# Decoder layer: two Mamba scans, decay memory, cross-attention, routed experts

A Trainium2 kernel in raw Bass, and a series of changes to it. Each change is traced through the code, then its result is given.

The kernel loops over the batch with one instruction stream per engine, ordered only by counting semaphores. In each Mamba block the scan runs in units, one per state `s` and half of the sequence: the scalar engine writes `bcol` and `da`, the pool forms `g`, the tensor engine transposes `g` into `psD`, the vector engine scans it into `h`, and `h` is transposed into `psA` and summed into `yT`. The unit semaphores `g_ready`, `dbu_full`, `scanned`, `hT_full` and `summed` start with a credit of one unit, so a wait can name the unit that last used a buffer. After the two blocks come a decay memory, cross-attention and layer norms, and the sync engine stores each batch element's result `x2_out` to `x2_dram`. Once all are stored, `x2` is loaded back for the routed experts and the final norm.

## The inputs

The reference program's inputs, by name, type and shape:

~~~text
x: float32 [4, 1024, 256]
ctx_768: float32 [4, 64, 192]
mask_BxS2_bf1: bool [4, 64]
L0_attn_norm1_w: float32 [256]
L0_attn_norm2_w: float32 [256]
L0_attn_in_proj_w: float32 [1024, 256]
L0_attn_in_proj_b: float32 [1024]
L0_attn_conv_w: float32 [512, 1, 4]
L0_attn_conv_b: float32 [512]
L0_attn_x_proj_w: float32 [96, 512]
L0_attn_dt_proj_w: float32 [512, 64]
L0_attn_dt_proj_b: float32 [512]
L0_attn_A_log: float32 [512, 16]
L0_attn_D_ssm: float32 [512]
L0_attn_out_proj_w: float32 [256, 512]
L0_attn_out_proj_b: float32 [256]
L0_attn_proj_write_w: float32 [256, 256]
L0_attn_proj_read_w: float32 [256, 256]
L0_attn_decay: float32 []
L0_xattn_Wq: float32 [256, 256]
L0_xattn_Wk: float32 [192, 256]
L0_xattn_Wv: float32 [192, 256]
L0_xattn_Wo: float32 [256, 256]
L0_ffn_Wg: float32 [256, 8]
L0_ffn_bg: float32 [8]
L0_ffn_W1: float32 [8, 256, 1024]
L0_ffn_b1: float32 [8, 1024]
L0_ffn_W2: float32 [8, 1024, 256]
L0_ffn_b2: float32 [8, 256]
L0_ffn_gamma: float32 [256]
L0_ffn_beta: float32 [256]
~~~

## The kernel

This version passes the check below. Parts that the changes do not touch are left out, as marked.

~~~python
from contextlib import ExitStack
import numpy as np
import concourse.bass as bass
from concourse import mybir
ALU = mybir.AluOpType
ACT = mybir.ActivationFunctionType
AX = mybir.AxisListType
F32 = mybir.dt.float32
I32 = mybir.dt.int32
U32 = mybir.dt.uint32
U8 = mybir.dt.uint8
P = 128
EPS = 1e-5
ALPHA = 0.1
MASKED = -1.0e30
SMALL_E = 2.0 ** -7
SHRINK = 2.0 ** -40
VAR_LIMIT = float(np.finfo(np.float32).max) * SHRINK ** 2
RING = 4
BANK = 512
def offsets(stages):
    at, first = 0, {}
    for name, count in stages:
        first[name] = at
        at += count
    return first, at
def decoder_layer(nc, x, ctxT, ctx_mask, norm1_w, norm2_w, in_wT, in_b, conv_w, conv_b, xp_wT, dt_wT, dt_b,
                  A_log, D_ssm, out_wT, out_b, write_wT, read_wT, decay, Wq, Wk, Wv, Wo,
                  Wg, bg, W1, b1, W2, b2, gamma, beta, out):
    B, T, D = x.shape
    DI = out_wT.shape[0]
    NS = A_log.shape[2]
    R = dt_wT.shape[0]
    TAPS = conv_w.shape[2]
    CD, M = ctxT.shape[1], ctxT.shape[2]
    HEADS = 16
    HD = D // HEADS
    E = Wg.shape[1]
    HID = W1.shape[2]
    TT = T // P
    KD = D // P
    KI = DI // P
    HALF = T // 2
    JT = HALF // P
    KH = HID // P
    CH = B * T // BANK
    NT = B * T // P
    CP = CD // 2
    VW = HD + 1
    assert HALF == BANK and M * 8 == BANK and KI * P == BANK
    MAMBA_A = [("xnT", 2 * KD), ("in", 4 * KI), ("rank", 2), ("bc", 2), ("uT", TT)]
    MAMBA_D = [("z", 2 * KI), ("y", 2 * KI), ("mo", TT // 2)]
    SEQ_A = [(f"{n}{m}", c) for m in range(2) for n, c in MAMBA_A] + [
        ("oT", 2 * KD), ("v", TT // 2), ("rT", 2 * KD),
        ("xaT", 2 * KD), ("qT", 2 * KD), ("probs", 3 * TT)]
    MEM_S = [(i, h) for i in range(TT) for h in range(2) if (h + 1) * JT > i]
    SEQ_D = [(f"{n}{m}", c) for m in range(2) for n, c in MAMBA_D] + [
        ("mem", len(MEM_S)), ("rp", TT // 2), ("score", 3 * TT), ("wo", TT // 2)]
    OFF_A, PER_A = offsets(SEQ_A)
    OFF_D, PER_D = offsets(SEQ_D)
    SETUP_D = 4
    assert PER_A % RING == 0 and PER_D % RING == 0 and all(v % RING == 0 for v in
           (OFF_A["uT1"], OFF_A["oT"], OFF_D["mem"]))
    def job_a(b, stage, j):
        return b * PER_A + (OFF_A[stage] + j)
    def job_d(b, stage, j):
        return b * PER_D + (SETUP_D + OFF_D[stage] + j)
    def bank_a(stage, j):
        return (OFF_A[stage] + j) % RING
    def bank_d(stage, j):
        return (OFF_D[stage] + j) % RING
    END_A, END_D = B * PER_A, SETUP_D + B * PER_D
    OFF_FA, PRE_FA = offsets([("x2T", KD * CH), ("combT", NT // 4)])
    OFF_FD, PRE_FD = offsets([("logits", 4), ("b2", NT // 2)])
    with ExitStack() as ctx:
        def sb(name, shape, dt=F32):
            return ctx.enter_context(nc.sbuf_tensor(name, shape, dt))
        def sem(name):
            return ctx.enter_context(nc.semaphore(name))
        psA = ctx.enter_context(nc.psum_tensor("psA", [P, RING, BANK], F32))
        psD = ctx.enter_context(nc.psum_tensor("psD", [P, RING, BANK], F32))
        x2_dram = nc.dram_tensor("x2_dram", (NT, P, D), F32, kind="Internal").ap()
# ... lines 83 to 115 left out
        bc = sb("bc", [P, TT, 2 * NS])
        bcol = sb("bcol", [P, 2, JT])
        mx = sb("mx", [P, 2, 8])
        rsum = sb("rsum", [P, HEADS])
        WORDS = 41100
        arena = sb("arena", [P, WORDS])
        at = [0]
        def carve(n):
            at[0] += n
            assert at[0] <= WORDS, at
            return arena[:, at[0] - n:at[0]]
        xin = carve(TT * D).rearrange("p (t d) -> p t d", d=D)
        x1 = carve(TT * D).rearrange("p (t d) -> p t d", d=D)
        base = carve(TT * D).rearrange("p (t d) -> p t d", d=D)
        g_flat = carve(2 * JT * DI)
        g = g_flat.rearrange("p (u j d) -> p u j d", u=2, j=JT)
        xn = g_flat[:, 0:TT * D].rearrange("p (t d) -> p t d", d=D)
        rank_sb = g_flat[0:R, 0:T]
# ... lines 134 to 222 left out
        bcol_ready = sem("bcol_ready")
        g_ready = sem("g_ready")
        da_ready = sem("da_ready")
        dbu_full = sem("dbu_full")
        scanned = sem("scanned")
        hT_full = sem("hT_full")
        summed = sem("summed")
        gated = sem("gated")
        xb_ready = sem("xb_ready")
        sum01 = sem("sum01")
        base_ready = sem("base_ready")
        ln_stats = sem("ln_stats")
        ln_done = sem("ln_done")
        blocks_ready = sem("blocks_ready")
        score_max = sem("score_max")
# ... lines 238 to 242 left out
        w2_loaded = [sem("w2_loaded0"), sem("w2_loaded1")]
        x2_stored = sem("x2_stored")
        x2_loaded = sem("x2_loaded")
        eps_ready = sem("eps_ready")
# ... lines 247 to 253 left out
        UNITS = 2 * NS
        def alone(engine):
            engine.sem_inc(waits_passed, 1)
        def unit(b, m, s, half):
            return b * (2 * UNITS) + s * 2 + (m * UNITS + half)
        def score_job(t, n):
            return n if t == 0 else 3 * t - 1 + n
        def out_job(t):
            return 3 * t + 4 if t + 1 < TT else 3 * TT - 1
        ROUTE_TOP = 2 * NT
        ROUTE_DIFF = ROUTE_TOP + 2
        ROUTE_ALL = ROUTE_DIFF + 5
        FIN_NORM = 3 * TT + 1
        FIN_PER = 2 * FIN_NORM + 3
# ... lines 268 to 282 left out
            (dt_b_sb[:, :], dt_b),
            (d_sb[:, :], D_ssm),
            (alog_sb[:, :, :], A_log),
            (out_b_sb[:, :], out_b.rearrange("(a n) -> a n", a=1).broadcast_to([P, D])),
            (lng[:, 0:1], decay.rearrange("(a n) -> a n", a=1).broadcast_to([P, 1])),
            (mask_u8[:, :, :], ctx_mask.rearrange("(a b) m -> a b m", a=1)),
            (wk_sb[:, :, :], Wk.rearrange("(c p) f -> p c f", p=CP)),
            (wv_sb[:, :, :], Wv.rearrange("(c p) f -> p c f", p=CP)),
            (wg_sb[:, :, :], Wg.rearrange("(k p) f -> p k f", p=P)),
            (bg_sb[:, :], bg.rearrange("(a n) -> a n", a=1).broadcast_to([P, E])),
            (b2_sb[:, :], b2),
            (gamma_sb[:, :], gamma.rearrange("(a n) -> a n", a=1).broadcast_to([P, D])),
            (beta_sb[:, :], beta.rearrange("(a n) -> a n", a=1).broadcast_to([P, D])),
            (b1_sb[:, :, :], b1),
        ] + [(ctx_sb[:, :, b, r * M:(r + 1) * M], ctxT[b].rearrange("(c p) m -> p c m", p=CP))
             for b in range(B) for r in range(2)]
        LOADED = 16 * len(loads)
        @block.sync
        def _(sp):
            sp.dma_start(xin, x[0].rearrange("(t p) d -> p t d", p=P)).then_inc(x_loaded, 16)
            for dst, src in loads:
                sp.dma_start(dst, src).then_inc(w_loaded, 16)
            def keep_x2(b):
                sp.wait_ge(ln_done, b * (2 * TT) + 2 * TT)
                sp.dma_start(x2_dram[bass.ds(b * TT, TT)].rearrange("t p d -> p t d"), x2_out).then_inc(x2_stored, 16)
            with sp.Fori(0, B - 1) as b:
                sp.wait_ge(sum01, b + 1)
                sp.dma_start(xin, x[bass.ds(b + 1, 1)].rearrange("a (t p) d -> p (a t) d", p=P))\
                  .then_inc(x_loaded, 16)
                keep_x2(b)
            keep_x2(B - 1)
            for e in range(2):
                sp.dma_start(w1_sb[:, e, :, :], W1[e].rearrange("(k p) f -> p k f", p=P)).then_inc(w1_loaded[e], 16)
                sp.dma_start(w2_sb[:, e, :, :], W2[e].rearrange("(k p) f -> p k f", p=P)).then_inc(w2_loaded[e], 16)
            sp.wait_ge(x2_stored, 16 * B)
            sp.dma_start(x2, x2_dram.rearrange("t p d -> p t d")).then_inc(x2_loaded, 16)
            with sp.Fori(1, E // 2) as pair:
                for r in range(2):
                    e = pair * 2
                    sp.wait_ge(dve_full, e * (CH * 2) + (END_D + PRE_FD + (r - 1) * CH * 2))
                    sp.dma_start(w1_sb[:, r, :, :], W1[bass.ds(e + r, 1)].rearrange("a (k p) f -> p (a k) f", p=P))\
                      .then_inc(w1_loaded[r], 16)
                    sp.dma_start(w2_sb[:, r, :, :], W2[bass.ds(e + r, 1)].rearrange("a (k p) f -> p (a k) f", p=P))\
                      .then_inc(w2_loaded[r], 16)
            out_v = out.rearrange("b (t p) d -> p (b t) d", p=P)
            for q in range(B):
                sp.wait_ge(fin_step, FIN_PER * (q + 1))
                sp.dma_start(out_v[:, q * TT:(q + 1) * TT, :], acc[:, q * TT:(q + 1) * TT, :]).then_inc(stored, 16)
            sp.wait_ge(stored, 16 * B)
        @block.gpsimd
        def _(pool):
            step = 0
            pool.memset(ident[:, :], 0.0).then_inc(consts_step, 1)
            pool.memset(ones[:, :], 1.0).then_inc(consts_ready, 1)
            pool.memset(headmask[:, :], 1.0 / float(HD) ** 0.5).then_inc(consts_step, 1)
            pool.memset(pairmask[:, :], 1.0).then_inc(consts_step, 1)
            pool.iota(iota_i, pattern=[[1, T]], base=-1, channel_multiplier=-1).then_inc(consts_ready, 1)
            pool.iota(expert_i[:, :], pattern=[[1, E]], base=0, channel_multiplier=0).then_inc(consts_ready, 1)
            pool.wait_ge(consts_step, 3)
            pool.affine_select(out=ident[:, :], in_=ident[:, :], compare_op=ALU.not_equal, fill=1.0, base=0,
                               pattern=[[-1, P]], channel_multiplier=1).then_inc(consts_ready, 1)
            pool.affine_select(out=headmask[:, :], in_=headmask[:, :], compare_op=ALU.is_ge, fill=0.0, base=0,
                               pattern=[[-HD, 8]], channel_multiplier=1).then_inc(consts_step, 1)
            pool.wait_ge(consts_step, 4)
            pool.affine_select(out=headmask[:, :], in_=headmask[:, :], compare_op=ALU.is_ge, fill=0.0, base=HD - 1,
                               pattern=[[HD, 8]], channel_multiplier=-1).then_inc(consts_ready, 1)
            pool.affine_select(out=pairmask[:, 0:1], in_=pairmask[:, 0:1], compare_op=ALU.is_ge, fill=0.0,
                               base=M - 1, pattern=[[0, 1]], channel_multiplier=-1).then_inc(consts_ready, 1)
            pool.affine_select(out=pairmask[:, 1:2], in_=pairmask[:, 1:2], compare_op=ALU.is_ge, fill=0.0,
                               base=-M, pattern=[[0, 1]], channel_multiplier=1).then_inc(consts_ready, 1)
            pool.wait_ge(act_setup, 5)
            pool.affine_select(out=strip[:, :], in_=strip[:, :], compare_op=ALU.is_ge, fill=0.0, base=-1,
                               pattern=[[1, T]], channel_multiplier=-1).then_inc(consts_ready, 1)
            pool.sem_inc(g_ready, JT)
            with pool.Fori(0, B) as b:
                for m in range(2):
                    if m == 0:
                        pool.wait_ge(ln_done, b * (2 * TT))
                        pool.wait_ge(x_loaded, b * 16 + 16)
                        pool.wait_ge(w_loaded, LOADED)
                        pool.tensor_tensor(base[:, :, :], xin[:, :, :],
                                           out_b_sb[:, :].unsqueeze(1).broadcast_to([P, TT, D]), ALU.add)\
                            .then_inc(xb_ready, 1)
                        pool.wait_ge(xb_ready, b + 1)
                    else:
                        pool.wait_ge(dve_drained, job_d(b, "mo0", TT // 2) + RING)
                        pool.tensor_tensor(base[:, :, :], xin[:, :, :], x1[:, :, :], ALU.add).then_inc(sum01, 1)
                    pool.wait_ge(dtu_ready, b * (2 * KI) + (m * KI + KI))
                    alone(pool)
                    pool.memset(yT_flat, 0.0).then_inc(y_zero, 1)
                    pool.wait_ge(act_drained, job_a(b, f"uT{m}", TT) + RING)
                    alone(pool)
                    with pool.Fori(0, NS) as s:
                        for half in range(2):
                            u = unit(b, m, s, half)
                            pool.wait_ge(bcol_ready, u + 1)
                            pool.wait_ge(dbu_full, u * KI)
                            alone(pool)
                            for j in range(JT):
                                pool.tensor_scalar(g[:, half, j, :], uT[:, half * JT + j, :], bcol[:, half, j:j + 1],
                                                   1.0, ALU.mult, ALU.mult).then_inc(g_ready, 1)
                pool.wait_ge(dve_drained, job_d(b, "mo1", TT // 2) + RING)
                pool.wait_ge(sum01, b + 1)
                pool.tensor_tensor(base[:, :, :], base[:, :, :], o2[:, :, :], ALU.add).then_inc(base_ready, 1)
                pool.wait_ge(base_ready, b * 2 + 1)
                alone(pool)
                pool.tensor_scalar(base[:, :, :], base[:, :, :], SHRINK, 1.0, ALU.mult, ALU.mult).then_inc(base_ready, 1)
        @block.scalar
        def _(act):
            act.sem_inc(act_drained, RING)
            act.wait_ge(eps_ready, 2)
            act.wait_ge(w_loaded, LOADED)
            act.activation(lng[:, 1:2], lng[:, 0:1], ACT.Abs).then_inc(act_setup, 1)
            act.activation(alog_sb[:, :, :], alog_sb[:, :, :], ACT.Exp).then_inc(act_setup, 1)
            act.wait_ge(act_setup, 2)
            act.activation(lng[:, 2:3], lng[:, 1:2], ACT.Exp, scale=-1.0).then_inc(act_setup, 1)
            act.wait_ge(act_setup, 3)
            act.activation(lng[:, 3:4], lng[:, 2:3], ACT.Ln, bias=1.0).then_inc(act_setup, 1)
            act.wait_ge(dve_setup, 4)
            act.activation(strip[:, :], strip[:, :], ACT.Exp, scale=lng[:, 5:6]).then_inc(act_setup, 1)
            def drain(job, bank, dst, width=BANK, func=ACT.Copy, **kw):
                act.wait_ge(act_full, job + 1)
                act.activation(dst, psA[:, bank, 0:width], func, **kw).then_inc(act_drained, 1)
            def turned(b, stage, dst, scale=None, shift=0):
                for j in range(2 * KD):
                    k, half = j // 2, j % 2
                    kw = {} if scale is None else {"scale": scale[:, k:k + 1]}
                    drain(job_a(b, stage, j), bank_a(stage, j),
                          dst[:, k, shift + half * HALF:shift + (half + 1) * HALF], **kw)
            def root_of(dst, src, scale, ready, eps=0):
                act.wait_ge(*ready)
                act.activation(dst, src, ACT.Sqrt, scale=scale, bias=eps_sb[:, eps:eps + 1]).then_inc(root, 1)
            def mamba(b, m):
                blk = b * 2 + m
                src = xin if m == 0 else x1
                if m == 0:
                    act.wait_ge(x_loaded, b * 16 + 16)
                    act.wait_ge(x2_stored, b * 16)
                else:
                    act.wait_ge(dve_drained, job_d(b, "mo0", TT // 2) + RING)
                for t in range(TT):
                    act.activation(xn[:, t, :], src[:, t, :], ACT.Square, accum_out=ss[:, t:t + 1]).then_inc(squares, 1)
                root_of(rt[:, :], ss[:, :], 1.0 / D, (squares, blk * TT + TT))
                turned(b, f"xnT{m}", xnT, norm_sb[:, m, :])
                act.wait_ge(pads_zero, blk + 1)
                for j in range(4 * KI):
                    f, half = j // 2, j % 2
                    if f < KI:
                        drain(job_a(b, f"in{m}", j), bank_a(f"in{m}", j),
                              pre[:, f, TAPS - 1 + half * HALF:TAPS - 1 + (half + 1) * HALF],
                              func=ACT.Identity, bias=in_b_sb[:, f:f + 1])
                    else:
                        drain(job_a(b, f"in{m}", j), bank_a(f"in{m}", j),
                              gate[:, f - KI, half * HALF:(half + 1) * HALF],
                              func=ACT.Silu, bias=in_b_sb[:, f:f + 1])
                for f in range(KI):
                    act.wait_ge(conv_step, blk * (TAPS * KI) + TAPS * (f + 1))
                    act.activation(xm[:, f, :], xm[:, f, :], ACT.Silu).then_inc(xm_ready, 1)
                for j in range(2):
                    act.wait_ge(act_full, job_a(b, f"rank{m}", j) + 1)
                    act.activation(rank_sb[:, j * HALF:(j + 1) * HALF], psA[0:R, bank_a(f"rank{m}", j), :], ACT.Copy)\
                       .then_inc(act_drained, 1)
                for j in range(2):
                    act.wait_ge(act_full, job_a(b, f"bc{m}", j) + 1)
                    act.activation(bc[:, j * JT:(j + 1) * JT, :], psA[:, bank_a(f"bc{m}", j), 0:JT * 2 * NS]
                                   .rearrange("p (t c) -> p t c", t=JT), ACT.Copy).then_inc(act_drained, 1)
                for f in range(KI):
                    act.wait_ge(dve_drained, job_d(b, f"z{m}", 2 * f + 1) + 1 + RING)
                    act.activation(soft_e[:, f, :], dt[:, f, :], ACT.Abs).then_inc(soft_step, 1)
                for f in range(KI):
                    act.wait_ge(soft_step, blk * (4 * KI) + f + 1)
                    act.activation(soft_e[:, f, :], soft_e[:, f, :], ACT.Exp, scale=-1.0).then_inc(soft_step, 1)
                for f in range(KI):
                    act.wait_ge(soft_step, blk * (4 * KI) + KI + f + 1)
                    act.activation(series[:, f, :], soft_e[:, f, :], ACT.Copy, scale=1.0 / 3.0, bias=-0.5)\
                       .then_inc(soft_step, 1)
                    act.activation(soft_ln[:, f, :], soft_e[:, f, :], ACT.Ln, bias=1.0).then_inc(soft_step, 1)
                for j in range(TT):
                    drain(job_a(b, f"uT{m}", j), bank_a(f"uT{m}", j), uT[:, j, :])
                act.wait_ge(dt_ready, blk * KI + KI)
                with act.Fori(0, NS) as s:
                    for half in range(2):
                        u = unit(b, m, s, half)
                        act.wait_ge(g_ready, u * JT)
                        act.activation(bcol[:, half, :], bc[:, half * JT:(half + 1) * JT, bass.ds(s, 1)]
                                       .rearrange("p t o -> p (t o)"), ACT.Copy).then_inc(bcol_ready, 1)
                        act.wait_ge(scanned, u * KI)
                        alone(act)
                        for f in range(KI):
                            act.activation(da[:, half, f, :], dt[:, f, half * HALF:(half + 1) * HALF], ACT.Exp,
                                           scale=negA[:, f, bass.ds(s, 1)]).then_inc(da_ready, 1)
            with act.Fori(0, B) as b:
                for m in range(2):
                    mamba(b, m)
                turned(b, "oT", oT, shift=1)
                for j in range(TT // 2):
                    drain(job_a(b, "v", j), bank_a("v", j), v_sb[:, 2 * j:2 * j + 2, :].rearrange("p t d -> p (t d)"))
                turned(b, "rT", rT)
                root_of(rt[:, :], aggr[:, :, 1], 1.0, (ln_stats, b * (4 * TT) + 2 * TT), 1)
                turned(b, "xaT", xaT)
                turned(b, "qT", qT)
                def exps(t):
                    for n in range(2):
                        act.wait_ge(dve_drained, job_d(b, "score", score_job(t, n)) + 1 + RING)
                        act.activation(prob[:, t % 2, n, :], prob[:, t % 2, n, :], ACT.Exp).then_inc(expo, 1)
                def rest_of(t):
                    for n in range(2):
                        drain(job_a(b, "probs", 3 * t + n), bank_a("probs", 3 * t + n), probT[:, t % 2, n, :])
                    act.wait_ge(act_full, job_a(b, "probs", 3 * t + 2) + 1)
                    act.activation(attT[:, :, t * P:(t + 1) * P], psA[:, bank_a("probs", 3 * t + 2), 0:KD * P]
                                   .rearrange("p (k t) -> p k t", k=KD), ACT.Copy).then_inc(act_drained, 1)
# ... lines 494 to 523 left out
        def _(pe):
            def claim_a(job):
                pe.wait_ge(act_drained, job + 1)
            def claim_d(job):
                pe.wait_ge(dve_drained, job + 1)
            def turn(b, stage, src):
                for j in range(2 * KD):
                    k, half = j // 2, j % 2
                    claim_a(job_a(b, stage, j))
                    for t in range(JT):
                        mm = pe.transpose(psA[:, bank_a(stage, j), t * P:(t + 1) * P],
                                          src[:, half * JT + t, k * P:(k + 1) * P], ident[:, :])
                    mm.then_inc(act_full, 1)
            def product(out_ap, pairs):
                for i, (lhs, rhs) in enumerate(pairs):
                    mm = pe.matmul(out_ap, lhs, rhs, start=i == 0, stop=i == len(pairs) - 1)
                return mm
            def token_rows(bank, ps, t0, lhs, rhs, tiles):
                for r in range(2):
                    mm = product(ps[:, bank, r * D:(r + 1) * D],
                                 [(lhs[:, k, (t0 + r) * P:(t0 + r + 1) * P], rhs[:, k, :]) for k in range(tiles)])
                return mm
# ... lines 546 to 557 left out
            def mamba(b, m):
# ... lines 559 to 574 left out
                for j in range(2):
                    claim_a(job_a(b, f"bc{m}", j))
                    for t in range(JT):
                        mm = product(psA[:, bank_a(f"bc{m}", j), t * 2 * NS:(t + 1) * 2 * NS],
                                     [(xm[:, k, (j * JT + t) * P:(j * JT + t + 1) * P], xp_w_sb[:, k, R:R + 2 * NS])
                                      for k in range(KI)])
                    mm.then_inc(act_full, 1)
                for j in range(2 * KI):
                    f, half = j // 2, j % 2
                    pe.wait_ge(act_drained, job_a(b, f"rank{m}", half) + 1 + RING)
                    claim_d(job_d(b, f"z{m}", j))
                    pe.matmul(psD[:, bank_d(f"z{m}", j), :], dt_w_sb[:, f * P:(f + 1) * P],
                              rank_sb[:, half * HALF:(half + 1) * HALF], start=True, stop=True).then_inc(dve_full, 1)
                pe.wait_ge(dtu_ready, blk * KI + KI)
                for j in range(TT):
                    claim_a(job_a(b, f"uT{m}", j))
                    for f in range(KI):
                        mm = pe.transpose(psA[:, bank_a(f"uT{m}", j), f * P:(f + 1) * P],
                                          dtu[:, f, j * P:(j + 1) * P], ident[:, :])
                    mm.then_inc(act_full, 1)
                pe.wait_ge(act_drained, job_a(b, f"uT{m}", TT) + RING)
                pe.wait_ge(dve_drained, job_d(b, f"z{m}", 2 * KI) + RING)
                def inputs(s, half):
                    u = unit(b, m, s, half)
                    pe.wait_ge(g_ready, u * JT + 2 * JT)
                    for f in range(KI):
                        pe.wait_ge(scanned, u * KI + (f + 1))
                        for j in range(JT):
                            mm = pe.transpose(psD[:, f, j * P:(j + 1) * P], g[:, half, j, f * P:(f + 1) * P], ident[:, :])
                        mm.then_inc(dbu_full, 1)
                def states(s, half):
                    u = unit(b, m, s, half)
                    pe.wait_ge(scanned, u * KI + 2 * KI)
                    for j in range(JT):
                        pe.wait_ge(summed, u * JT + (j + 1))
                        for f in range(KI):
                            mm = pe.transpose(psA[:, j, f * P:(f + 1) * P], h[:, half, f, j * P:(j + 1) * P], ident[:, :])
                        mm.then_inc(hT_full, 1)
                inputs(0, 0)
                with pe.Fori(0, NS - 1) as s:
                    inputs(s, 1)
                    states(s, 0)
                    inputs(s + 1, 0)
                    states(s, 1)
                inputs(NS - 1, 1)
                states(NS - 1, 0)
                states(NS - 1, 1)
                last = unit(b, m, NS - 1, 1)
                pe.wait_ge(summed, last * JT + 2 * JT)
                for j in range(2 * KI):
                    f, half = j // 2, j % 2
                    claim_d(job_d(b, f"y{m}", j))
                    for t in range(JT):
                        mm = pe.transpose(psD[:, bank_d(f"y{m}", j), t * P:(t + 1) * P],
                                          yT[:, half * JT + t, f * P:(f + 1) * P], ident[:, :])
                    mm.then_inc(dve_full, 1)
                pe.wait_ge(gated, blk * KI + KI)
                for j in range(TT // 2):
                    claim_d(job_d(b, f"mo{m}", j))
                    token_rows(bank_d(f"mo{m}", j), psD, 2 * j, y, out_w_sb, KI).then_inc(dve_full, 1)
            pe.sem_inc(hT_full, JT)
            pe.sem_inc(dbu_full, KI)
            with pe.Fori(0, B) as b:
                for m in range(2):
                    mamba(b, m)
                pe.wait_ge(dve_drained, job_d(b, "mo1", TT // 2) + RING)
                turn(b, "oT", o2)
                pe.wait_ge(act_drained, job_a(b, "oT", 2 * KD) + RING)
                pe.wait_ge(blocks_ready, b * 3 + 1)
                for j in range(TT // 2):
                    claim_a(job_a(b, "v", j))
                    token_rows(bank_a("v", j), psA, 2 * j, oT[:, :, 1:T + 1], write_w_sb, KD).then_inc(act_full, 1)
                for j, (i, half) in enumerate(MEM_S):
                    lo, hi = max(P * i, half * HALF), (half + 1) * HALF
                    claim_d(job_d(b, "mem", j))
                    product(psD[:, bank_d("mem", j), 0:hi - lo],
                            [(oT[:, k, P * i:P * i + P], oT[:, k, 1 + lo:1 + hi]) for k in range(KD)]).then_inc(dve_full, 1)
                pe.wait_ge(act_drained, job_a(b, "v", TT // 2) + RING)
                pe.wait_ge(dve_drained, job_d(b, "mem", len(MEM_S)) + RING)
                for j in range(2 * KD):
                    k, half = j // 2, j % 2
# ... lines 656 to 664 left out
                for j in range(TT // 2):
                    claim_d(job_d(b, "rp", j))
                    token_rows(bank_d("rp", j), psD, 2 * j, rT, read_w_sb, KD).then_inc(dve_full, 1)
                pe.wait_ge(ln_done, b * (2 * TT) + TT)
                turn(b, "xaT", xa)
                pe.wait_ge(act_drained, job_a(b, "xaT", 2 * KD) + RING)
# ... lines 671 to 677 left out
                def scores(t):
                    for n in range(2):
                        j = score_job(t, n)
                        claim_d(job_d(b, "score", j))
                        bank = psD[:, bank_d("score", j), :]
                        pe.matmul(bank, qT[:, n, t * P:(t + 1) * P], kblk[:, n, :, :].rearrange("p h m -> p (h m)"),
                                  start=True, stop=False)
                        pe.matmul(bank.rearrange("p (h m) -> p h m", h=8), ones[0:1, :], mask_row[0:1, bass.ds(b, 1), :].broadcast_to([1, 8, M]),
                                  start=False, stop=True).then_inc(dve_full, 1)
# ... lines 687 to 701 left out
                def turn_heads(t):
                    pe.wait_ge(dve_drained, job_d(b, "score", out_job(t)) + 1 + RING)
                    claim_a(job_a(b, "probs", 3 * t + 2))
                    for k in range(KD):
                        mm = pe.transpose(psA[:, bank_a("probs", 3 * t + 2), k * P:(k + 1) * P],
                                          att[:, t % 2, k * P:(k + 1) * P], ident[:, :])
                    mm.then_inc(act_full, 1)
# ... lines 709 to 753 left out
                    with pe.Fori(0, CH // 2) as c2:
                        for q in range(2):
                            chunk = e * CH + (c2 * 2 + q)
                            job = chunk * KH + (END_A + PRE_FA)
                            for k in range(KH):
                                claim_a(job + k)
                                mm = product(psA[:, k % RING, :],
                                             [(w1_sb[:, r, i, k * P:(k + 1) * P], x2T[:, i, bass.ds((c2 * 2 + q) * BANK, BANK)])
                                              for i in range(KD)])
                                mm.then_inc(act_full, 1)
                            pe.wait_ge(act_drained, job + (KH + RING))
                            for j in range(2):
                                n = chunk * 2 + (END_D + PRE_FD + j)
                                claim_d(n)
                                token_rows((END_D + PRE_FD + 2 * q + j) % RING, psD, 2 * j, hT, w2_sb[:, r], KH)\
                                    .then_inc(dve_full, 1)
        @block.vector
        def _(dve):
            dve.sem_inc(dve_drained, RING)
            dve.sem_inc(scanned, KI)
            dve.sem_inc(summed, JT)
            dve.memset(eps_sb[:, 0:1], EPS).then_inc(eps_ready, 1)
            dve.memset(eps_sb[:, 1:2], EPS * SHRINK ** 2).then_inc(eps_ready, 1)
            dve.wait_ge(consts_ready, 3)
            dve.tensor_scalar(strip[:, :], iota_i, 0.0, None, ALU.max).then_inc(dve_setup, 1)
            dve.tensor_copy(expert_id[:, :], expert_i[:, :]).then_inc(expert_ready, 1)
            dve.wait_ge(w_loaded, LOADED)
            dve.tensor_scalar(lng[:, 4:5], lng[:, 0:1], -1.0, 0.0, ALU.mult, ALU.max).then_inc(dve_setup, 1)
            dve.wait_ge(act_setup, 4)
            dve.tensor_scalar(negA[:, :, :], alog_sb[:, :, :], -1.0, None, ALU.mult).then_inc(dve_setup, 1)
            dve.wait_ge(dve_setup, 3)
            dve.tensor_scalar(lng[:, 5:6], lng[:, 4:5], lng[:, 3:4], -1.0, ALU.add, ALU.mult).then_inc(dve_setup, 1)
            dve.tensor_scalar(mask_row[:, :, :], mask_u8[:, :, :], -1.0, -MASKED, ALU.add, ALU.mult).then_inc(dve_setup, 1)
            dve.wait_ge(expert_ready, 1)
            dve.wait_ge(consts_ready, 8)
            for m in range(KD):
                dve.wait_ge(dve_full, m + 1)
                dve.tensor_copy(kT[:, m, :, :].rearrange("p b m -> p (b m)"), psD[:, m, 0:B * M]).then_inc(dve_drained, 1)
            for j in range(B // 2):
                dve.wait_ge(dve_full, KD + j + 1)
                dve.tensor_copy(vdup[:, 2 * j:2 * j + 2, :].rearrange("p b d -> p (b d)"), psD[:, KD + j, :])\
                   .then_inc(dve_drained, 1)
            def mamba(b, m):
# ... lines 797 to 818 left out
                for f in range(KI):
                    done = blk * (4 * KI) + 4 * f
                    dve.wait_ge(soft_step, blk * (4 * KI) + (2 * KI + 2 * f + 2))
                    dve.tensor_tensor(series[:, f, :], series[:, f, :], soft_e[:, f, :], ALU.mult).then_inc(series_step, 1)
                    dve.tensor_scalar(is_small[:, f, :], soft_e[:, f, :], SMALL_E, None, ALU.is_lt).then_inc(series_step, 1)
                    dve.wait_ge(series_step, done + 1)
                    dve.scalar_tensor_tensor(series[:, f, :], series[:, f, :], 1.0, soft_e[:, f, :],
                                             op0=ALU.add, op1=ALU.mult).then_inc(series_step, 1)
                    dve.wait_ge(series_step, done + 3)
                    alone(dve)
                    dve.copy_predicated(soft_ln[:, f, :], is_small[:, f, :], series[:, f, :]).then_inc(series_step, 1)
                    dve.wait_ge(series_step, done + 4)
                    dve.scalar_tensor_tensor(dt[:, f, :], dt[:, f, :], 0.0, soft_ln[:, f, :],
                                             op0=ALU.max, op1=ALU.add).then_inc(dt_ready, 1)
                for f in range(KI):
                    dve.wait_ge(dt_ready, blk * KI + f + 1)
                    dve.tensor_tensor(dtu[:, f, :], dt[:, f, :], xm[:, f, :], ALU.mult).then_inc(dtu_ready, 1)
                def scans(s, half):
                    u = unit(b, m, s, half)
                    dve.wait_ge(hT_full, u * JT)
                    if half == 1:
                        dve.wait_ge(scanned, u * KI + KI)
                    for f in range(KI):
                        dve.wait_ge(da_ready, u * KI + (f + 1))
                        dve.wait_ge(dbu_full, u * KI + (KI + f + 1))
                        start = 0.0 if half == 0 else h[:, 0, f, HALF - 1:HALF]
                        dve.tensor_tensor_scan(h[:, half, f, :], da[:, half, f, :], psD[:, f, :], start,
                                               ALU.mult, ALU.add).then_inc(scanned, 1)
                def sums(s, half):
                    u = unit(b, m, s, half)
                    dve.wait_ge(summed, u * JT)
                    for j in range(JT):
                        t = half * JT + j
                        dve.wait_ge(hT_full, u * JT + (JT + j + 1))
                        dve.scalar_tensor_tensor(yT[:, t, :], psA[:, j, :],
                                                 bc[:, t, bass.ds(s + NS, 1)], yT[:, t, :],
                                                 op0=ALU.mult, op1=ALU.add).then_inc(summed, 1)
                dve.wait_ge(y_zero, blk + 1)
                dve.wait_ge(act_drained, job_a(b, f"uT{m}", TT) + RING)
                scans(0, 0)
                with dve.Fori(0, NS - 1) as s:
                    scans(s, 1)
                    sums(s, 0)
                    scans(s + 1, 0)
                    sums(s, 1)
                scans(NS - 1, 1)
                sums(NS - 1, 0)
                sums(NS - 1, 1)
                for j in range(2 * KI):
                    f, half = j // 2, j % 2
                    dve.wait_ge(dve_full, job_d(b, f"y{m}", j) + 1)
                    dve.scalar_tensor_tensor(y[:, f, half * HALF:(half + 1) * HALF], xm[:, f, half * HALF:(half + 1) * HALF],
                                             d_sb[:, f:f + 1], psD[:, bank_d(f"y{m}", j), :],
# ... lines 872 to 887 left out
            def layer_norm(b, n, z, dst):
# ... lines 889 to 901 left out
                for t in range(TT):
                    dve.tensor_scalar(dst[:, t, :], z[:, t, :], aggr[:, t, 0:1], rs[:, t:t + 1],
                                      ALU.subtract, ALU.mult).then_inc(ln_done, 1)
            with dve.Fori(0, B) as b:
                for m in range(2):
# ... lines 907 to 914 left out
                for k in range(KD):
                    last = dve.tensor_tensor(kblk[:, k, :, :], kT[:, k, bass.ds(b, 1), :].broadcast_to([P, 8, M]),
                                             headmask[:, :].unsqueeze(2).broadcast_to([P, 8, M]), ALU.mult)
                last.then_inc(blocks_ready, 1)
                for r in range(2):
                    dve.tensor_scalar(vblk[:, :, r, 0:HD], vdup[:, bass.ds(b, 1), :].rearrange(
                        "p o (q r d) -> p (o q) r d", r=2, d=HD)[:, :, r, :], pairmask[:, r:r + 1], None, ALU.mult)
                    last = dve.tensor_copy(vblk[:, :, r, HD:VW], pairmask[:, r:r + 1].unsqueeze(1)
                                           .broadcast_to([P, HEADS // 2, 1]))
                last.then_inc(blocks_ready, 1)
                dve.wait_ge(base_ready, b * 2 + 2)
                for j in range(TT // 2):
# ... lines 927 to 933 left out
                def less_max(t):
                    for n in range(2):
                        j = score_job(t, n)
                        bank = psD[:, bank_d("score", j), :].rearrange("p (h m) -> p h m", h=8)
                        dve.wait_ge(dve_full, job_d(b, "score", j) + 1)
                        dve.tensor_reduce(mx[:, n, :], bank, AX.X, ALU.max).then_inc(score_max, 1)
                        dve.wait_ge(score_max, b * (2 * TT) + (2 * t + n + 1))
                        if t >= 2:
                            dve.wait_ge(act_full, job_a(b, "probs", 3 * (t - 2) + n) + 1)
                        dve.tensor_tensor(prob[:, t % 2, n, :].rearrange("p (h m) -> p h m", h=8), bank,
                                          mx[:, n, :].unsqueeze(2).broadcast_to([P, 8, M]), ALU.subtract)\
                           .then_inc(dve_drained, 1)
                def normalise(t):
                    bank = psD[:, bank_d("score", out_job(t)), 0:HEADS * VW].rearrange("p (h d) -> p h d", h=HEADS)
                    dve.wait_ge(dve_full, job_d(b, "score", out_job(t)) + 1)
                    dve.reciprocal(rsum[:, :], bank[:, :, HD]).then_inc(sum_inv, 1)
                    dve.wait_ge(sum_inv, b * TT + (t + 1))
                    if t >= 2:
                        dve.wait_ge(act_full, job_a(b, "probs", 3 * (t - 2) + 2) + 1)
                    dve.tensor_tensor(att[:, t % 2, :].rearrange("p (h d) -> p h d", h=HEADS), bank[:, :, 0:HD],
                                      rsum[:, :].unsqueeze(2).broadcast_to([P, HEADS, HD]), ALU.mult)\
                       .then_inc(dve_drained, 1)
# ... lines 956 to 1006 left out
            with dve.Fori(0, E) as e:
                with dve.Fori(0, CH // 2) as c2:
                    for q in range(2):
                        for j in range(2):
# ... lines 1011 to 1014 left out
                            for r in range(2):
                                t = c2 * 8 + (4 * q + 2 * j + r)
                                last = dve.scalar_tensor_tensor(
                                    acc[:, bass.ds(t, 1), :].rearrange("p o d -> p (o d)"), bank[:, r * D:(r + 1) * D],
                                    comb[:, bass.ds(t, 1), bass.ds(e, 1)].rearrange("p o q -> p (o q)"),
                                    acc[:, bass.ds(t, 1), :].rearrange("p o d -> p (o d)"),
                                    op0=ALU.mult, op1=ALU.add)
                            last.then_inc(dve_drained, 1)
            dve.wait_ge(dve_drained, END_D + PRE_FD + E * CH * 2 + RING)
            n = 0
            def fin(ins):
                nonlocal n
                n += 1
                ins.then_inc(fin_step, 1)
# ... lines 1029 to 1053 left out
    def vec(v):
        return v.reshape(-1, 128).T
    def rows(v):
        return v.reshape(v.shape[0] // 128, 128, -1).transpose(1, 0, 2)
# ... lines 1058 to 1072 left out
def kernel(**inputs):
# ... lines 1074 to 1079 left out
    for name, a in _layouts(_np, {k: _np.asarray(v) for k, v in inputs.items()}).items():
        a = _np.ascontiguousarray(a)
        arrays[f"in_{name}"] = a
        args.append(nc.dram_tensor(f"in_{name}", a.shape, _mybir.dt.from_np(a.dtype), kind="ExternalInput").ap())
    shape = tuple(inputs["x"].shape)
    args.append(nc.dram_tensor("out_0", shape, _mybir.dt.float32, kind="ExternalOutput").ap())
# ... lines 1086 to 1089 left out
~~~

## The check

Each version is built for the chip and then run in the instruction-level simulator with its race detector on. The run must end, and the outputs must be finite and agree with the reference within bounds. A version can fail by a data race (a PSUM bank conflict among them), a semaphore race, a deadlock, NaN or inf, wrong values, a read of memory that it has not written, or a refusal by the build. The simulator fills memory that was never written with NaN and refuses most reads of bytes that still belong to an earlier tile.

## Change 1, to the kernel above

~~~diff
--- before.py
+++ after.py
@@ -463,10 +463,10 @@
                 with act.Fori(0, NS) as s:
                     for half in range(2):
                         u = unit(b, m, s, half)
-                        act.wait_ge(g_ready, u * JT)
+                        act.wait_ge(g_ready, u * JT + 1)
                         act.activation(bcol[:, half, :], bc[:, half * JT:(half + 1) * JT, bass.ds(s, 1)]
                                        .rearrange("p t o -> p (t o)"), ACT.Copy).then_inc(bcol_ready, 1)
-                        act.wait_ge(scanned, u * KI)
+                        act.wait_ge(scanned, u * KI + 1)
                         alone(act)
                         for f in range(KI):
                             act.activation(da[:, half, f, :], dt[:, f, half * HALF:(half + 1) * HALF], ACT.Exp,
~~~

The change raises by one the count at which the scalar engine waits on `g_ready` before writing `bcol` and on `scanned` before writing `da`, in every unit. Two things are to be checked: whether the scan that the raised `scanned` wait needs can always run before this unit's `da` is written, and whether the extra `g_ready` count can always arrive before this unit's `bcol_ready`.

With the credit `dve.sem_inc(scanned, KI)`, KI = 4, a count of u * KI means units 0 to u-2 are scanned, and u * KI + 1 adds the f = 0 scan of unit u-1. That scan waits for `da_ready` at (u-1) * KI + 1, raised by earlier scalar instructions, and for `dbu_full`, whose transposes need the four `g` tiles of unit u-1. Ahead of it on the vector engine stands `sums` of unit u-3, fed by `states` of unit u-3, which the tensor engine issues before `inputs` of unit u-1. No step uses unit u, and at u = 0 the credit of 4 meets 1.

For `g_ready`, credit JT = 4, the extra count is the first `tensor_scalar` of unit u-1. The pool holds it for `bcol_ready` at u, raised by the scalar engine's previous unit, and for `dbu_full` at (u-1) * KI, reached by the transposes of unit u-3. It arrives without unit u's `bcol_ready`.

Both larger counts still include unit u-2, the last reader of `bcol[:, half, :]` and `da[:, half, f, :]`, so the buffers stay protected and no circle forms.

Verdict: it passes the check.

Result: the version passed the check.

## Change 2, on top of change 1

~~~diff
--- before.py
+++ after.py
@@ -299,6 +299,7 @@
         LOADED = 16 * len(loads)
         @block.sync
         def _(sp):
+            sp.sem_inc(x2_stored, 16)
             sp.dma_start(xin, x[0].rearrange("(t p) d -> p t d", p=P)).then_inc(x_loaded, 16)
             for dst, src in loads:
                 sp.dma_start(dst, src).then_inc(w_loaded, 16)
@@ -314,7 +315,7 @@
             for e in range(2):
                 sp.dma_start(w1_sb[:, e, :, :], W1[e].rearrange("(k p) f -> p k f", p=P)).then_inc(w1_loaded[e], 16)
                 sp.dma_start(w2_sb[:, e, :, :], W2[e].rearrange("(k p) f -> p k f", p=P)).then_inc(w2_loaded[e], 16)
-            sp.wait_ge(x2_stored, 16 * B)
+            sp.wait_ge(x2_stored, 16 * B + 16)
             sp.dma_start(x2, x2_dram.rearrange("t p d -> p t d")).then_inc(x2_loaded, 16)
             with sp.Fori(1, E // 2) as pair:
                 for r in range(2):
@@ -353,7 +354,7 @@
             pool.wait_ge(act_setup, 5)
             pool.affine_select(out=strip[:, :], in_=strip[:, :], compare_op=ALU.is_ge, fill=0.0, base=-1,
                                pattern=[[1, T]], channel_multiplier=-1).then_inc(consts_ready, 1)
-            pool.sem_inc(g_ready, JT)
+            pool.sem_inc(g_ready, JT + 1)
             with pool.Fori(0, B) as b:
                 for m in range(2):
                     if m == 0:
@@ -596,17 +597,17 @@
                 pe.wait_ge(dve_drained, job_d(b, f"z{m}", 2 * KI) + RING)
                 def inputs(s, half):
                     u = unit(b, m, s, half)
-                    pe.wait_ge(g_ready, u * JT + 2 * JT)
+                    pe.wait_ge(g_ready, u * JT + (2 * JT + 1))
                     for f in range(KI):
-                        pe.wait_ge(scanned, u * KI + (f + 1))
+                        pe.wait_ge(scanned, u * KI + (f + 2))
                         for j in range(JT):
                             mm = pe.transpose(psD[:, f, j * P:(j + 1) * P], g[:, half, j, f * P:(f + 1) * P], ident[:, :])
                         mm.then_inc(dbu_full, 1)
                 def states(s, half):
                     u = unit(b, m, s, half)
-                    pe.wait_ge(scanned, u * KI + 2 * KI)
+                    pe.wait_ge(scanned, u * KI + (2 * KI + 1))
                     for j in range(JT):
-                        pe.wait_ge(summed, u * JT + (j + 1))
+                        pe.wait_ge(summed, u * JT + (j + 2))
                         for f in range(KI):
                             mm = pe.transpose(psA[:, j, f * P:(f + 1) * P], h[:, half, f, j * P:(j + 1) * P], ident[:, :])
                         mm.then_inc(hT_full, 1)
@@ -620,7 +621,7 @@
                 states(NS - 1, 0)
                 states(NS - 1, 1)
                 last = unit(b, m, NS - 1, 1)
-                pe.wait_ge(summed, last * JT + 2 * JT)
+                pe.wait_ge(summed, last * JT + (2 * JT + 1))
                 for j in range(2 * KI):
                     f, half = j // 2, j % 2
                     claim_d(job_d(b, f"y{m}", j))
@@ -632,8 +633,8 @@
                 for j in range(TT // 2):
                     claim_d(job_d(b, f"mo{m}", j))
                     token_rows(bank_d(f"mo{m}", j), psD, 2 * j, y, out_w_sb, KI).then_inc(dve_full, 1)
-            pe.sem_inc(hT_full, JT)
-            pe.sem_inc(dbu_full, KI)
+            pe.sem_inc(hT_full, JT + 1)
+            pe.sem_inc(dbu_full, KI + 1)
             with pe.Fori(0, B) as b:
                 for m in range(2):
                     mamba(b, m)
@@ -770,8 +771,8 @@
         @block.vector
         def _(dve):
             dve.sem_inc(dve_drained, RING)
-            dve.sem_inc(scanned, KI)
-            dve.sem_inc(summed, JT)
+            dve.sem_inc(scanned, KI + 1)
+            dve.sem_inc(summed, JT + 1)
             dve.memset(eps_sb[:, 0:1], EPS).then_inc(eps_ready, 1)
             dve.memset(eps_sb[:, 1:2], EPS * SHRINK ** 2).then_inc(eps_ready, 1)
             dve.wait_ge(consts_ready, 3)
~~~

The change adds one increment to the opening credits of five unit-loop semaphores and 16 to `x2_stored`, and raises the tensor engine's waits and the final `x2_stored` wait to match. Two things are to be checked: whether the `dbu_full` and `hT_full` waits in `scans` and `sums` still follow the transposes they read, and whether `act.wait_ge(x2_stored, b * 16)` still covers the previous store.

Take unit 0 of the first block, f = 0. In `scans`, `dve.wait_ge(dbu_full, u * KI + (KI + f + 1))` asks for 5, and the new credit `pe.sem_inc(dbu_full, KI + 1)` is 5. The `hT_full` wait asks for 0. So once `y_zero` and `da_ready` are 1, the scan may read `psD[:, f, :]` with no transpose of unit 0 done.

The tensor engine writes that same bank in `inputs`. It waits for `g_ready` at 9, the credit of 5 and four `g` tiles, and for `scanned` at 2, which the credit of 5 already meets. Neither engine waits for the other. The Trainium skill's PSUM page forbids two engines in one bank and quadrant at once, reads included, so the vector read and the transpose can collide, and the scan may also take data left by an earlier stage.

In `sums` the `hT_full` wait is one short in the same way, 5 against a credit of 5, but it comes after these scans. `act.wait_ge(x2_stored, b * 16)` is also met by the credit at b = 1, leaving the first store uncovered; that is a whole batch element later.

Verdict: it fails with a data race.

Result: the version failed with a data race.

~~~text
PsumBankConflict: PSUM bank conflict (core 0): PE WRITE(psD) and the earlier DVE READ(psD) both use PSUM bank 4, partitions 0-31, and nothing orders them: the earlier instruction is DVE instruction #71 and engine PE is only synchronized with DVE instructions through #70. Two engines may not access one 2048-byte PSUM bank within the same 32-partition quadrant at the same time, reads included and whether or not their bytes overlap (here partitions 0-127 on DVE and 0-127 on PE): the bank is one single-ported RAM per partition and the hardware does not arbitrate. On trn2 the NEFF runs to completion and NRT reports TRAINIUM_NC_ERROR_TYPE_PSUM_COLLISION (NRT_EXEC_COMPLETED_WITH_ERR, code 1004), a colliding read can return corrupted data and a colliding Activation or DVE write is mostly dropped; measured for every pairing of a PE write, an Activation read or write and a DVE read or write in one block, clean across quadrants and across banks. Order the two with a semaphore wait, or put them on different banks. (neuron-cc's scheduler fences such pairs, in a pass concourse does not run; Tile serializes the accesses to each PSUM bank.)
[cut]
~~~

## Change 3, on top of change 1

~~~diff
--- before.py
+++ after.py
@@ -299,6 +299,7 @@
         LOADED = 16 * len(loads)
         @block.sync
         def _(sp):
+            sp.sem_inc(x2_stored, 16)
             sp.dma_start(xin, x[0].rearrange("(t p) d -> p t d", p=P)).then_inc(x_loaded, 16)
             for dst, src in loads:
                 sp.dma_start(dst, src).then_inc(w_loaded, 16)
@@ -314,7 +315,7 @@
             for e in range(2):
                 sp.dma_start(w1_sb[:, e, :, :], W1[e].rearrange("(k p) f -> p k f", p=P)).then_inc(w1_loaded[e], 16)
                 sp.dma_start(w2_sb[:, e, :, :], W2[e].rearrange("(k p) f -> p k f", p=P)).then_inc(w2_loaded[e], 16)
-            sp.wait_ge(x2_stored, 16 * B)
+            sp.wait_ge(x2_stored, 16 * B + 16)
             sp.dma_start(x2, x2_dram.rearrange("t p d -> p t d")).then_inc(x2_loaded, 16)
             with sp.Fori(1, E // 2) as pair:
                 for r in range(2):
@@ -353,11 +354,11 @@
             pool.wait_ge(act_setup, 5)
             pool.affine_select(out=strip[:, :], in_=strip[:, :], compare_op=ALU.is_ge, fill=0.0, base=-1,
                                pattern=[[1, T]], channel_multiplier=-1).then_inc(consts_ready, 1)
-            pool.sem_inc(g_ready, JT)
+            pool.sem_inc(g_ready, JT + 1)
             with pool.Fori(0, B) as b:
                 for m in range(2):
                     if m == 0:
-                        pool.wait_ge(ln_done, b * (2 * TT))
+                        pool.wait_ge(x2_stored, b * 16 + 16)
                         pool.wait_ge(x_loaded, b * 16 + 16)
                         pool.wait_ge(w_loaded, LOADED)
                         pool.tensor_tensor(base[:, :, :], xin[:, :, :],
@@ -376,7 +377,7 @@
                         for half in range(2):
                             u = unit(b, m, s, half)
                             pool.wait_ge(bcol_ready, u + 1)
-                            pool.wait_ge(dbu_full, u * KI)
+                            pool.wait_ge(dbu_full, u * KI + 1)
                             alone(pool)
                             for j in range(JT):
                                 pool.tensor_scalar(g[:, half, j, :], uT[:, half * JT + j, :], bcol[:, half, j:j + 1],
@@ -417,7 +418,7 @@
                 src = xin if m == 0 else x1
                 if m == 0:
                     act.wait_ge(x_loaded, b * 16 + 16)
-                    act.wait_ge(x2_stored, b * 16)
+                    act.wait_ge(x2_stored, b * 16 + 16)
                 else:
                     act.wait_ge(dve_drained, job_d(b, "mo0", TT // 2) + RING)
                 for t in range(TT):
@@ -596,17 +597,17 @@
                 pe.wait_ge(dve_drained, job_d(b, f"z{m}", 2 * KI) + RING)
                 def inputs(s, half):
                     u = unit(b, m, s, half)
-                    pe.wait_ge(g_ready, u * JT + 2 * JT)
+                    pe.wait_ge(g_ready, u * JT + (2 * JT + 1))
                     for f in range(KI):
-                        pe.wait_ge(scanned, u * KI + (f + 1))
+                        pe.wait_ge(scanned, u * KI + (f + 2))
                         for j in range(JT):
                             mm = pe.transpose(psD[:, f, j * P:(j + 1) * P], g[:, half, j, f * P:(f + 1) * P], ident[:, :])
                         mm.then_inc(dbu_full, 1)
                 def states(s, half):
                     u = unit(b, m, s, half)
-                    pe.wait_ge(scanned, u * KI + 2 * KI)
+                    pe.wait_ge(scanned, u * KI + (2 * KI + 1))
                     for j in range(JT):
-                        pe.wait_ge(summed, u * JT + (j + 1))
+                        pe.wait_ge(summed, u * JT + (j + 2))
                         for f in range(KI):
                             mm = pe.transpose(psA[:, j, f * P:(f + 1) * P], h[:, half, f, j * P:(j + 1) * P], ident[:, :])
                         mm.then_inc(hT_full, 1)
@@ -620,7 +621,7 @@
                 states(NS - 1, 0)
                 states(NS - 1, 1)
                 last = unit(b, m, NS - 1, 1)
-                pe.wait_ge(summed, last * JT + 2 * JT)
+                pe.wait_ge(summed, last * JT + (2 * JT + 1))
                 for j in range(2 * KI):
                     f, half = j // 2, j % 2
                     claim_d(job_d(b, f"y{m}", j))
@@ -632,8 +633,8 @@
                 for j in range(TT // 2):
                     claim_d(job_d(b, f"mo{m}", j))
                     token_rows(bank_d(f"mo{m}", j), psD, 2 * j, y, out_w_sb, KI).then_inc(dve_full, 1)
-            pe.sem_inc(hT_full, JT)
-            pe.sem_inc(dbu_full, KI)
+            pe.sem_inc(hT_full, JT + 1)
+            pe.sem_inc(dbu_full, KI + 1)
             with pe.Fori(0, B) as b:
                 for m in range(2):
                     mamba(b, m)
@@ -770,8 +771,8 @@
         @block.vector
         def _(dve):
             dve.sem_inc(dve_drained, RING)
-            dve.sem_inc(scanned, KI)
-            dve.sem_inc(summed, JT)
+            dve.sem_inc(scanned, KI + 1)
+            dve.sem_inc(summed, JT + 1)
             dve.memset(eps_sb[:, 0:1], EPS).then_inc(eps_ready, 1)
             dve.memset(eps_sb[:, 1:2], EPS * SHRINK ** 2).then_inc(eps_ready, 1)
             dve.wait_ge(consts_ready, 3)
@@ -835,21 +836,21 @@
                     dve.tensor_tensor(dtu[:, f, :], dt[:, f, :], xm[:, f, :], ALU.mult).then_inc(dtu_ready, 1)
                 def scans(s, half):
                     u = unit(b, m, s, half)
-                    dve.wait_ge(hT_full, u * JT)
+                    dve.wait_ge(hT_full, u * JT + 1)
                     if half == 1:
-                        dve.wait_ge(scanned, u * KI + KI)
+                        dve.wait_ge(scanned, u * KI + (KI + 1))
                     for f in range(KI):
                         dve.wait_ge(da_ready, u * KI + (f + 1))
-                        dve.wait_ge(dbu_full, u * KI + (KI + f + 1))
+                        dve.wait_ge(dbu_full, u * KI + (KI + f + 2))
                         start = 0.0 if half == 0 else h[:, 0, f, HALF - 1:HALF]
                         dve.tensor_tensor_scan(h[:, half, f, :], da[:, half, f, :], psD[:, f, :], start,
                                                ALU.mult, ALU.add).then_inc(scanned, 1)
                 def sums(s, half):
                     u = unit(b, m, s, half)
-                    dve.wait_ge(summed, u * JT)
+                    dve.wait_ge(summed, u * JT + 1)
                     for j in range(JT):
                         t = half * JT + j
-                        dve.wait_ge(hT_full, u * JT + (JT + j + 1))
+                        dve.wait_ge(hT_full, u * JT + (JT + j + 2))
                         dve.scalar_tensor_tensor(yT[:, t, :], psA[:, j, :],
                                                  bc[:, t, bass.ds(s + NS, 1)], yT[:, t, :],
                                                  op0=ALU.mult, op1=ALU.add).then_inc(summed, 1)
~~~

The change raises the opening credits of six semaphores, raises waits on them across the engines, and replaces the pool's `ln_done` wait before `base` with one on `x2_stored`. Two things are to be checked: whether `x2_stored` at `b * 16 + 16` implies that `layer_norm` has finished with `base`, and whether each wait on a credited semaphore stands for the same event as before.

`x2_stored` starts at 16 and gains 16 per store, so `b * 16 + 16` means b stores have landed. The sync engine issues the store of element b-1 only after `sp.wait_ge(ln_done, b * (2 * TT) + 2 * TT)` taken at b-1, a count of b * 2 * TT, which is the count the pool's replaced line asked for. Everything that count ordered before the write of `base` stays ordered. At b = 0 the credit meets 16; later, store b-1 needs nothing from the pool past its iteration b-1, so no circle closes.

For the unit semaphores each credit grows by one. `inputs`, `states`, `scans`, `sums`, the wait on `summed` at `last`, and the pool's `dbu_full` wait grow by one too, so each names the same `g` tile, transpose, scan or sum. The scalar engine's counts stay at `u * JT + 1` and `u * KI + 1`; less the credits of 5, they now mean u-1 full units, 0 to u-2. With two halves, unit u-2 is the last reader of `bcol[:, half, :]` and `da[:, half, f, :]`, so both are still free. The scalar engine's `x2_stored` wait and the final one carry the same extra 16.

Verdict: it passes the check.

Result: the version passed the check.

## Change 4, on top of change 3

~~~diff
--- before.py
+++ after.py
@@ -358,7 +358,7 @@
             with pool.Fori(0, B) as b:
                 for m in range(2):
                     if m == 0:
-                        pool.wait_ge(x2_stored, b * 16 + 16)
+                        pool.wait_ge(ln_done, b * (2 * TT))
                         pool.wait_ge(x_loaded, b * 16 + 16)
                         pool.wait_ge(w_loaded, LOADED)
                         pool.tensor_tensor(base[:, :, :], xin[:, :, :],
~~~

The change makes the pool wait on `ln_done` at `b * (2 * TT)`, instead of on `x2_stored`, before it writes `base` for a new batch element. Two things are to be checked: whether that `ln_done` count covers every earlier access to `base`, and whether the pool's later writes to `yT_flat` and `g` stay ordered after the `x2_out` store through other waits.

The pool's last write of `base` for element b-1 raises `base_ready` to b * 2, and the vector engine waits for that count before the `for j in range(TT // 2)` loop that follows in its stream and the norms of that element. `ln_done` gains TT from the closing `tensor_scalar` loop of each `layer_norm`, 2 * TT per element, so `b * (2 * TT)` is reached when the last of them for element b-1 is done, behind that work in the strict vector FIFO. At b = 0 it asks for 0. `base` is its own `carve(TT * D)`, while the store reads `x2_out`, and the starting kernel, which has this same wait here, passes the check, so a store still in flight does not meet the new write.

The pool clears `yT_flat` after `dtu_ready` at b * (2 * KI) + KI for m = 0. Those products need `dt_ready` of this block, which needs `soft_step` beyond blk * (4 * KI). A block gives exactly 4 * KI, so this takes scalar activations of this block, issued after `act.wait_ge(x2_stored, b * 16 + 16)`. That wait means b stores have landed. The writes of `g` come later and wait for `bcol_ready` at u + 1, raised by the same scalar stream, so they also follow the store.

Verdict: it passes the check.

Result: the version passed the check.
